# A change to a kernel

A Trainium2 kernel in raw Bass. Each change is traced through the code before it is run; then its result is given, and at the end why.

## The inputs

From the reference program:

~~~python
kernel_name = 'mk_flamingo_gated_d4_seqx_r8_903d22'
~~~

The reference program's inputs, by name, type and shape:

~~~text
x: float32 [32, 128, 128]
itok_S_0_31: int32 [128]
ctx_1024: float32 [32, 128, 128]
mask_1x1xSxS2_ik0: int32 [1, 1, 128, 128]
g_xattn: float32 [4]
g_ffn: float32 [4]
L0_ffn_phi_w: float32 [2048, 128]
L0_ffn_phi_b: float32 [2048]
L0_ffn_expert_w: float32 [64, 128, 128]
L0_ffn_expert_b: float32 [64, 128]
L1_xattn_Wq: float32 [128, 128]
L1_xattn_bq: float32 [128]
L1_xattn_Wk: float32 [128, 128]
L1_xattn_bk: float32 [128]
L1_xattn_Wv: float32 [128, 128]
L1_xattn_bv: float32 [128]
L1_xattn_Wo: float32 [128, 128]
L1_xattn_bo: float32 [128]
L1_ffn_centroids: float32 [16, 128]
L1_ffn_expert_biases: float32 [16]
L1_ffn_Wr: float32 [16, 128, 128]
L1_ffn_br: float32 [16, 128]
L1_ffn_Ws: float32 [2, 128, 128]
L1_ffn_bs: float32 [2, 128]
L2_ffn_gate_w: float32 [128, 8]
L2_ffn_w1: float32 [8, 128, 512]
L2_ffn_w2: float32 [8, 512, 128]
L3_xattn_Wq: float32 [128, 128]
L3_xattn_bq: float32 [128]
L3_xattn_Wk: float32 [128, 128]
L3_xattn_bk: float32 [128]
L3_xattn_Wv: float32 [128, 128]
L3_xattn_bv: float32 [128]
L3_xattn_Wo: float32 [128, 128]
L3_xattn_bo: float32 [128]
L3_ffn_gate_w: float32 [128, 8]
L3_ffn_gate_b: float32 [8]
L3_ffn_w1: float32 [8, 128, 512]
L3_ffn_b1: float32 [8, 512]
L3_ffn_w2: float32 [8, 512, 128]
L3_ffn_b2: float32 [8, 128]
~~~

## The kernel

This version passes the check below. Parts that the changes do not touch are left out, as marked.

~~~python
import numpy as np
from contextlib import ExitStack
import concourse.bass as bass
from concourse import mybir
F32 = mybir.dt.float32
F32R = mybir.dt.float32r
BF16 = mybir.dt.bfloat16
I32 = mybir.dt.int32
ALU = mybir.AluOpType
ACT = mybir.ActivationFunctionType
AX = mybir.AxisListType
B, S, D = 32, 128, 128
GB = 4
NG = B // GB
GD = GB * D
# ... lines 16 to 18 left out
H, HD = 16, 8
NR = 16
NX, FF = 8, 512
FC = FF // 128
CAP = 32
# ... lines 24 to 27 left out
        self.eng, self.sem, self.base, self.k = eng, sem, 0, 0
    def link(self, ins):
        ins.then_inc(self.sem, 1)
        self.k += 1
        self.eng.wait_ge(self.sem, self.base + self.k)
    def mark(self, ins):
        ins.then_inc(self.sem, 1)
        self.k += 1
        return self.k
    def need(self, k):
        self.eng.wait_ge(self.sem, self.base + k)
# ... lines 39 to 45 left out
class Stage:
# ... lines 47 to 55 left out
    def sb(self, name, shape, dt=F32):
        return self.ctx.enter_context(self.nc.sbuf_tensor(f"{self.name}_{name}", shape, dt))
    def bank(self, name, dt=F32):
        return self.ctx.enter_context(self.nc.psum_tensor(f"{self.name}_{name}", [128, 512], dt))
# ... lines 60 to 66 left out
        self.st, self.p = st, p
        self.xn = [st.sb(f"xn{u}", [128, GB, D]) for u in range(2)]
        self.xnT = [st.sb(f"xnT{u}", [128, GD]) for u in range(2)]
        self.ps = st.bank("frontT")
        self.xn_ready = st.sem("xn_ready")
# ... lines 72 to 75 left out
    def vector(self, eng, n, u, counted=True):
# ... lines 77 to 92 left out
    def scalar(self, eng, n, u, counted=True):
# ... lines 94 to 100 left out
def credit(eng, *pairs):
    for sem, n in pairs:
        eng.sem_inc(sem, n)
# ... lines 104 to 106 left out
        self.st, self.p = st, p
        self.stats = st.sb("bn", [128, GB, 6])
        self.mv = st.sb("mv", [128, 2, GB, 2])
        self.var_ready = st.sem("var_ready")
        self.rstd_done = st.sem("rstd_done")
        self.waited = st.sem("tail_waited")
    def vector(self, eng, n, u, steps, last):
        if last is not None:
            steps.link(last)
        steps.need(self.row_stats(eng, n, u, steps))
        steps.need(self.combine(eng, n, u, steps))
        self.hand_over(eng, n, u)
    def row_stats(self, eng, n, u, steps):
        nc, p = self.st.nc, self.p
        stand(eng, self.waited)
        for j in range(GB):
            ins = nc.vector.bn_stats(self.stats[:, j, :], p.X[:, bass.ds(n * GB + j, 1), :].rearrange("p a d -> p (a d)"))
        return steps.mark(ins)
    def combine(self, eng, n, u, steps):
        eng.wait_ge(self.rstd_done, n + 1)
        stand(eng, self.waited)
        for j in range(GB):
            ins = self.st.nc.vector.bn_aggr(self.mv[:, u, j, :], self.stats[:, j, :])
        return steps.mark(ins)
    def hand_over(self, eng, n, u):
        nc = self.st.nc
        stand(eng, self.waited)
        nc.vector.tensor_copy(self.p.mean[:, bass.ds(n * GB, GB)], self.mv[:, u, :, 0])
        nc.vector.tensor_scalar(self.mv[:, u, :, 1], self.mv[:, u, :, 1], EPS, None, ALU.add)\
            .then_inc(self.var_ready, 1)
    def gpsimd(self, eng, n, u):
        nc, p = self.st.nc, self.p
        eng.wait_ge(self.var_ready, n + 2)
        nc.gpsimd.tensor_tensor(p.rstd[:, bass.ds(n * GB, GB)], self.mv[:, u, :, 1], p.mhalf[:, 0:GB], ALU.pow)\
            .then_inc(self.rstd_done, 1)
def over_groups(eng, body, steps=None, per=0):
# ... lines 143 to 151 left out
def over_groups_skewed(eng, body, steps=None, per=0):
# ... lines 153 to 166 left out
    for rows in (96, 64, 32):
# ... lines 168 to 173 left out
        xn = [st.sb(f"xn{u}", [128, GB, D]) for u in range(2)]
        xnT = st.sb("xnT", [128, B, S])
        wring = [st.sb(f"wring{u}", [128, PB, D]) for u in range(2)]
        yT = st.sb("yT", [128, B, S])
        ctxT = st.sb("ctxT", [128, B, D])
# ... lines 179 to 186 left out
        mh_ready, var_ready, rstd_ready, v_step = st.sem("mh"), st.sem("var"), st.sem("rstd"), st.sem("v_step")
        xn_ready, xT_ps, xT_ready = st.sem("xn_ready"), st.sem("xT_ps"), st.sem("xT_ready")
# ... lines 189 to 336 left out
        self.st, self.size, self.ng = st, size, 512 // size
        self.phiT, self.bias3 = phiT, bias3
        self.banks = [st.bank(f"logits{i}") for i in range(2)]
        self.E = [st.sb(f"E{i}", [128, 512]) for i in range(self.RING)]
# ... lines 341 to 345 left out
        self.exp_done = st.sem("exp_done")
# ... lines 347 to 350 left out
    def bank(self, w):
        return self.banks[w % 2]
# ... lines 353 to 385 left out
    def gpsimd(self, eng, k, w):
        e = self.grouped(w)
        eng.wait_ge(self.inverse_done, k + 1)
        self.st.nc.gpsimd.tensor_tensor(e, e, self.r[:, w % 2, :].unsqueeze(2)
                                        .to_broadcast([128, self.ng, self.size]), ALU.mult).then_inc(self.probs_ready, 1)
NQ = NE_L0 // 512
UG = GB * NQ
# ... lines 393 to 411 left out
            def group(n, u, first, more):
                for w in range(UG):
                    soft.vector(v, n * UG + w, w, not (first and w == 0))
                    if w == UG // 2 and more:
                        v.wait_ge(probs_used, n * UG + soft.RING)
                        front.vector(v, n + 1, 1 - u, False)
# ... lines 418 to 427 left out
            def group(n, u, first, more):
                for w in range(UG):
                    soft.scalar_exp(a, n * UG + w, w)
                    if w == UG // 2 and more:
                        if not first:
                            a.wait_ge(soft.logits_ready, n * UG)
                        front.scalar(a, n + 1, 1 - u, False)
# ... lines 435 to 473 left out
        ew_in, tr, v_step, var_ready, rs_ready = st.sem("ew_in"), st.sem("tr"), st.sem("v_step"), st.sem("var"), st.sem("rs")
# ... lines 475 to 539 left out
def stage_b2(nc, p, d, yn, Yt):
    LAG = 3
    with Stage(nc, "B2") as st:
        front, tail = Front(st, p), Tail(st, p)
# ... lines 544 to 548 left out
        v_step = st.sem("v_step")
        ct_moved, ct_used = st.sem("ct_moved"), st.sem("ct_used")
        scratch = nc.dram_tensor("slots_scratch", (NP, NL, 128), F32, kind="Internal").ap()
        put, Yt_in = st.sem("put"), st.sem("Yt_in")
# ... lines 553 to 564 left out
            def group(n, u, first, more):
                for w in range(UG):
                    soft.gpsimd(g, n * UG + w, w)
                    if w == 10 and not first:
                        tail.gpsimd(g, n - 1, 1 - u)
# ... lines 570 to 572 left out
        def _(v):
# ... lines 574 to 581 left out
            def group(n, u, first, more):
                for w in range(UG):
                    soft.vector(v, n * UG + w, w, not (first and w == 0))
                    if w == 4 and more:
                        v.wait_ge(ct_ready, n * UG + soft.RING)
                        front.vector(v, n + 1, 1 - u, False)
                    if w == 8 and not first:
                        finish(n - 1, 1 - u)
# ... lines 590 to 594 left out
        def _(a):
            credit(a, (front.xnT_ready, 1), (ct_moved, 2))
            front.scalar(a, 0, 0, False)
            def move(k, w):
                a.wait_ge(ct_ready, k + 1 + soft.RING)
                a.wait_ge(ct_used, k + 1)
                nc.scalar.activation(CT[w % 2][:], ct_ps[w % 2][:], ACT.Copy).then_inc(ct_moved, 1)
            def group(n, u, first, more):
# ... lines 603 to 614 left out
        def _(t):
            credit(t, (ct_ready, soft.RING), (ct_used, 2))
            front.tensor(t, 0, 0)
            def turn(k, w):
                t.wait_ge(soft.probs_ready, k + 3)
                t.wait_ge(ct_moved, k + 1)
                for c in range(4):
                    ins = nc.tensor.transpose(ct_ps[w % 2][:, c * 128:(c + 1) * 128],
                                              soft.E[w % soft.RING][:, c * 128:(c + 1) * 128], p.ident[:])
                ins.then_inc(ct_ready, 1)
            def combine(k, w, u):
                t.wait_ge(ct_moved, k + 3)
                j, q = w // NQ, w % NQ
                for c in range(4):
                    ins = nc.tensor.matmul(y_ps[u][:, j * 128:(j + 1) * 128], CT[w % 2][:, c * 128:(c + 1) * 128],
                                           Yt[:, 4 * q + c, :], start=(q == 0 and c == 0), stop=(q == 3 and c == 3))
                ins.then_inc(ct_used, 1)
            def group(n, u, first, more):
                t.wait_ge(front.xnT_ready, n + 2)
                for w in range(UG):
# ... lines 635 to 638 left out
                    if w == LAG + 1 and not first:
                        t.wait_ge(tail.var_ready, n)
# ... lines 641 to 644 left out
                    elif not first:
                        combine(k - LAG - 1, w - LAG - 1 + UG, 1 - u)
                    if w == UG // 2 and more:
                        front.tensor(t, n + 1, 1 - u)
            over_groups_skewed(t, group)
            for w in range(UG, UG + LAG + 1):
                if w < UG + LAG:
                    turn((NG - 1) * UG + w - LAG, w - LAG)
                combine((NG - 1) * UG + w - LAG - 1, w - LAG - 1, 1)
# ... lines 654 to 667 stand in the diff
        cT = [st.sb(f"cT{u}", [128, GD]) for u in range(2)]
        wn = ["WqT", "WkT", "WvT", "WoT"] + (["WqrT", "WkrT"] if rope else [])
        W_all = st.sb("W", [128, len(wn), 128])
        W = {k: W_all[:, i, :] for i, k in enumerate(wn)}
        bn = ["bq", "bk", "bv"] + (["bqr", "bkr"] if rope else [])
        bias_all = st.sb("bias", [128, len(bn)])
        bias = {k: bias_all[:, i:i + 1] for i, k in enumerate(bn)}
        if rope:
            tab_all = st.sb("tab", [128, 4, S])
            tab = {k: tab_all[:, i, :] for i, k in enumerate(("cosq", "sinq", "cosk", "sink"))}
        bo, gcb, bvb = st.sb("bo", [128, 128]), st.sb("gcb", [128, 128]), st.sb("bvb", [128, 128])
        mi, mneg = st.sb("mi", [128, 128], I32), st.sb("mneg", [128, 128], BF16)
        t1 = {k: st.sb(f"t1{k}", [128, GD]) for k in "qk"}
        t2 = {k: st.sb(f"t2{k}", [128, GD]) for k in "qk"} if rope else None
# ... lines 682 to 726 stand in the diff
                        sp.dma_start(split_d[k][u][i], part[:].bitcast(F32)).then_inc(s[k + "_put"], 16)
                sp.wait_ge(s["q_put"], (n + 1) * 32)
                for r, i in enumerate((0, 0, 1)):
                    sp.dma_start(QS[u][r * HW:(r + 1) * HW, :, :].bitcast(F32),
                                 split_d["q"][u][i].rearrange("(g p) k -> p g k", g=NHG)).then_inc(s_qin[u], 16)
                sp.wait_ge(s["k_put"], (n + 1) * 32)
                for r, i in enumerate((0, 1, 0)):
                    for h4 in range(NHG):
# ... lines 735 to 753 stand in the diff
                if first:
# ... lines 755 to 960 stand in the diff
                elif use == "v":
                    for j in range(GB):
                        ins = nc.tensor.matmul(bank[:, j * 128:(j + 1) * 128], cT[u][:, j * 128:(j + 1) * 128],
# ... lines 964 to 1045 stand in the diff
    def __init__(self, st, p, name, ne, over_chosen):
        self.st, self.p, self.name, self.ne, self.over_chosen = st, p, name, ne, over_chosen
        self.W = st.sb("rW", [128, ne])
        self.b = st.sb("rb", [128, ne])
        self.L = st.sb("rL", [128, GB, ne + 8])
        self.mr = st.sb("rmr", [128, GB, ne + 8])
        self.top, self.rv = st.sb("rtop", [128, GB, 8]), st.sb("rrv", [128, GB, 8])
        self.E, self.r = st.sb("rE", [128, GB, ne]), st.sb("rr", [128, GB])
        self.G = [st.sb(f"G{u}", [128, GB, ne]) for u in range(2)]
        self.GT = [st.sb(f"GT{u}", [128, 128]) for u in range(2)]
        self.ps = st.bank("route")
# ... lines 1057 to 1060 left out
    def load(self, eng, d):
        eng.dma_start(self.W[:], d[self.name + "_rW"]).then_inc(self.in_, 16)
        eng.dma_start(self.b[:], d[self.name + "_rb"].to_broadcast([128, self.ne])).then_inc(self.in_, 16)
# ... lines 1064 to 1075 left out
    def vector(self, eng, n, u, steps):
        self.choose(eng, n, steps)
        self.weigh(eng, n, u, steps)
# ... lines 1079 to 1110 left out
    def scalar_exp(self, eng, n):
        eng.wait_ge(self.diff, n + 1)
        self.st.nc.scalar.activation(self.E[:], self.E[:], ACT.Exp).then_inc(self.exp, 1)
    def tensor_turn(self, eng, n, u):
        eng.wait_ge(self.G_ready, n + 1)
        stand(eng, self.turn_waited)
        self.st.nc.tensor.transpose(self.ps[0:GB * self.ne, 128:256], self.G[u][:].rearrange("p a e -> p (a e)"),
                                    self.p.ident[:]).then_inc(self.GT_ps, 1)
# ... lines 1119 to 1122 left out
def stage_l1_ffn(nc, p, d):
    NO = NR // 2
    with Stage(nc, "F1") as st:
        front, tail = Front(st, p), Tail(st, p)
# ... lines 1127 to 1136 left out
        s = {k: st.sem(k) for k in ("w_in", "blk_in", "zeroed", "v_step", "ws_ready", "e_ready", "even_used", "odd_used",
                                    "odd_added", "odd_taken")}
# ... lines 1139 to 1166 left out
            steps = Steps(v, s["v_step"])
# ... lines 1168 to 1273 left out
def stage_l2_attn(nc, p, d):
    SCALE = float(np.sqrt(D // 16))
    with Stage(nc, "A2") as st:
        tail = Tail(st, p)
        cT, cN = st.sb("cT", [128, B, S]), st.sb("cN", [128, B, D])
        negm, sums = st.sb("negm", [128, 2, GB]), st.sb("sums", [128, 4, GB])
        xn, xnT, E, PT = ([st.sb(f"{k}{u}", [128, GD]) for u in range(2)] for k in ("xn", "xnT", "E", "PT"))
        front = st.bank("front")
        sc, pt, po = ([st.bank(f"{k}{u}") for u in range(2)] for k in ("sc", "pt", "po"))
# ... lines 1283 to 1299 left out
            steps = Steps(v, s["v_step"])
# ... lines 1301 to 1321 left out
                    nc.vector.tensor_copy(PT[t % 2][:], pt[t % 2][:]).then_inc(s["pt_moved"], 1)
                if scored:
                    steps.need(top)
                    nc.vector.tensor_scalar(negm[:, u1, :], negm[:, u1, :], SCALE, None, ALU.mult).then_inc(s["max_ready"], 1)
# ... lines 1326 to 1405 left out
def stage_l2_ffn(nc, p, d, gate):
    NP2 = B // 2
    SL = NX * CAP
    HB = B // 2
    RW = B * NX // 128
    NQ2 = 2 * NX
    PUT = NX + 1
    HP = NP2 // 2
    with Stage(nc, "F2") as st:
        tail = Tail(st, p)
        xn = st.sb("xn", [128, B, D])
        rot = [st.sb(f"rot{i}", [128, GD]) for i in range(2)]
        xg = st.sb("xg", [128, B, SL])
# ... lines 1419 to 1422 left out
        iota, upper = st.sb("iota", [128, 2 * SL]), st.sb("upper", [128, 128])
        W = st.sb("W", [128, NX])
# ... lines 1425 to 1427 left out
        PT = [st.sb(f"PT{i}", [128, S]) for i in range(RW)]
# ... lines 1429 to 1460 left out
            steps = Steps(v, s["v_step"])
# ... lines 1462 to 1546 left out
            def take(i):
                a.wait_ge(s["gathered"], i + 1)
                nc.scalar.activation(xg[:, 2 * i:2 * i + 2, :], gb[i % 2][:].rearrange("p (a c) -> p a c", a=2), ACT.Copy)\
                    .then_inc(s["xg_ready"], 1)
# ... lines 1551 to 1667 left out
def stage_l3_ffn(nc, p, d, name, gate, out):
    with Stage(nc, name) as st:
# ... lines 1670 to 1672 left out
        w1hi, w1lo = (st.sb(f"w1{k}", [128, NX, FF], F32R) for k in ("hi", "lo"))
        w2 = st.sb("w2", [128, NX, FC, 128])
        xhi, xlo = ([st.sb(f"x{k}{u}", [128, GD], F32R) for u in range(2)] for k in ("hi", "lo"))
# ... lines 1676 to 1682 left out
        s = {k: st.sem(k) for k in ("w_in", "blk_in", "zeroed", "v_step", "h_ps", "h_ready", "y_ready", "y_used",
                                    "init_ready", "init_used", "w1_in0", "w1_in1", "w2_in1", "w1_split", "x_split", "x_new", "stored")}
# ... lines 1685 to 1707 left out
            steps = Steps(v, s["v_step"])
# ... lines 1709 to 1776 left out
        def _(t):
# ... lines 1778 to 1797 left out
            def group(n, u, first, more):
# ... lines 1799 to 1828 left out
                t.sem_inc(front.xnT_used, 1)
                t.sem_inc(front.xn_used, 1)
# ... lines 1831 to 1833 left out
def stage_out(nc, p, out):
    with Stage(nc, "O") as st:
# ... lines 1836 to 1838 left out
        def _(sp):
            sp.dma_start(out, p.X[:]).then_inc(stored, 16)
# ... lines 1841 to 1843 left out
def build(nc, d, out, layers=range(1, 9)):
    ctx = ExitStack()
    with ctx:
        p = P()
        def sb(name, shape, dt=F32, at=ctx):
            return at.enter_context(nc.sbuf_tensor(name, shape, dt))
        p.X = sb("X", [128, B, D])
        p.mean, p.rstd, p.mhalf = sb("mean", [128, B]), sb("rstd", [128, B]), sb("mhalf", [128, B])
        p.gate, p.ident = sb("gate", [128, 8]), sb("ident", [128, 128])
        p.ident16 = sb("ident16", [128, 128], BF16)
# ... lines 1854 to 1865 left out
        p.KS = [sb(f"KS{u}", [3 * HW, NHG, NHG, GD], F32R) for u in range(2)]
# ... lines 1867 to 1874 left out
        if 7 in layers:
            stage_attn(nc, p, d, "L3", 3, False, 3 not in layers)
        if 8 in layers:
            stage_l3_ffn(nc, p, d, "F3", 7, out)
        else:
            stage_out(nc, p, out)
def attn_layouts(name, n, c, w, rope):
# ... lines 1882 to 1889 stand in the diff
    inv = (1.0 / 10000.0 ** (np.arange(half, dtype=np.float32) / half)).astype(np.float32)
    ang = np.arange(S, dtype=np.float32)[None, :] * inv[:, None]
    cos, sin = np.cos(ang).astype(np.float32), np.sin(ang).astype(np.float32)
    cos = np.tile(np.concatenate([cos, cos]), (H, 1))
    sin = np.tile(np.concatenate([-sin, sin]), (H, 1))
    sc = np.float32(HD ** -0.5)
    return {"rope": np.ascontiguousarray(np.stack([cos * sc, sin * sc, cos, sin], axis=1))}
def layouts(x, itok_S_0_31, ctx_1024, mask_1x1xSxS2_ik0, g_xattn, g_ffn, **w):
    c = np.ascontiguousarray
    n = lambda a: np.asarray(a)
    return {
# ... lines 1901 to 1917 left out
        "iota": np.tile(np.arange(1, CAP + 1, dtype=np.float32), 2 * NX).reshape(1, 2 * NX * CAP),
# ... lines 1919 to 1937 left out
~~~

## The check

Each version is built for the chip and then run in the instruction-level simulator with its race detector on. The run must end, and the outputs must be finite and agree with the reference within bounds. A version can fail by a data race, a semaphore race, a deadlock, NaN or inf, wrong values, a read of memory that it has not written, or a refusal by the build. The simulator fills memory that was never written with NaN and refuses most reads of bytes that still belong to an earlier tile. The race detector takes semaphore waits and drains, with what follows from them, as order. Queue order serves between TensorE's matmuls and transposes, except in the row-tile case below; on another engine it does not order a compute instruction's write after an earlier compute instruction's read, whatever the distance. It also counts as data races, when nothing orders them, two engines on one PSUM bank and 32-partition quadrant, reads included; two matmuls from different row tiles of one tiling mode into one bank and quadrant; and two Pool instructions in which different Q7 cores both read or both write the same 16 partitions, the cores being counted from each operand's start partition. A wait on an engine's compute instruction covers its earlier compute instructions. Most reads of SBUF or PSUM bytes last written under another tensor's name are refused, padding included.

## Change 1, to the kernel above

~~~diff
--- before.py
+++ after.py
@@ -654,14 +654,23 @@
 NHG = 4
 HW = NHG * HD
 def stage_attn(nc, p, d, name, gate, rope, first):
-    PRJ = 6 if rope else 4
-    AUX = PRJ + 2
-    LAST = (NG - 1) * AUX + PRJ + 2
     uses = ["x", "q", "qr", "k", "kr", "v"] if rope else ["x", "q", "k", "v"]
     PUT = {"x": 1, "q": 3, "qr": 4, "k": 5, "kr": 6, "v": 7}
     TAKE = {"x": 2, "q": 4, "qr": 5, "k": 6, "kr": 7, "v": 9}
-    def project_base(n, first):
-        return 2 + PRJ if first else n * AUX + PRJ
+    OUT_PUT, OUT_TAKE = 9, 11
+    TURN, ATTEND, DIVIDE = 2, 4, 6
+    NU = NG * UG
+    turn_of = {("const", 0): 0}
+    for use in uses:
+        turn_of[use, 0] = len(turn_of)
+    for n in range(NG):
+        for w in range(UG):
+            for use in uses:
+                if n + 1 < NG and PUT[use] == w:
+                    turn_of[use, n + 1] = len(turn_of)
+            if n and w == OUT_PUT:
+                turn_of["out", n - 1] = len(turn_of)
+    turn_of["out", NG - 1] = len(turn_of)
     with Stage(nc, name) as st:
         xn = [st.sb(f"xn{u}", [128, GB, D]) for u in range(2)]
         xnT = st.sb("xnT", [128, GD])
@@ -682,45 +691,55 @@
         hi = {k: st.sb(f"{k}hi", [128, GD], F32R) for k in "qk"}
         lo = {k: st.sb(f"{k}lo", [128, GD], F32R) for k in "qk"}
         QS = [st.sb(f"QS{u}", [3 * HW, NHG, GD], F32R) for u in range(2)]
-        VZ = [st.sb(f"VZ{u}", [128, GB, H * HW]) for u in range(2)]
-        negm = st.sb("negm", [128, 2, NHG])
-        sums = st.sb("sums", [128, 2, GB * H])
+        VZ = [st.sb(f"VZ{u}", [128, GB, NHG * 128]) for u in range(2)]
+        OZ = st.sb("OZ", [128, NHG * 128])
+        negm = st.sb("negm", [128, 4, NHG])
         E = [st.sb(f"E{i}", [128, 512]) for i in range(4)]
-        PT = [st.sb(f"PT{i}", [128, 512]) for i in range(2)]
-        R = st.sb("R", [128, GD])
-        rT, OT = st.sb("rT", [128, GD]), st.sb("OT", [128, GD])
+        PT = [st.sb(f"PT{i}", [128, 512]) for i in range(3)]
+        rinv = [st.sb(f"rinv{i}", [128, 128]) for i in range(2)]
+        OT = [st.sb(f"OT{u}", [128, GD]) for u in range(2)]
         tail = Tail(st, p)
         aux = [st.bank(f"aux{i}") for i in range(2)]
         sc = [st.bank(f"sc{i}") for i in range(2)]
         pt = [st.bank(f"pt{i}") for i in range(2)]
-        po = [st.bank(f"po{i}") for i in range(2)]
+        pp = [st.bank(f"pp{i}") for i in range(2)]
         s = {k: st.sem(k) for k in (
-            "w_in", "c_in0", "c_in1", "v_step", "xn_ready", "aux_full", "aux_free",
-            "q_split", "k_split", "q_put", "k_put", "sc_ready", "max_ready",
-            "pt_ready", "pt_moved", "av_done", "v_ready", "const_ready", "zeroed", "VZ_zeroed", "q_sum", "k_sum", "q_hi", "k_hi", "R_ready", "OT_ready", "exp_one")}
+            "w_in", "c_in0", "c_in1", "v_step", "xn_ready", "aux_full", "aux_free0", "aux_free1",
+            "q_split", "k_split", "q_put", "k_put", "q_taken", "k_taken", "q_sum", "k_sum", "q_hi", "k_hi",
+            "sc_ready", "max_ready", "sub_done", "exp_done", "pt_ready", "pt_moved", "av_done", "inv_done",
+            "OT_ready", "v_ready", "const_ready", "zeroed", "VZ_zeroed")}
         s_qin = [st.sem(f"q_in{u}") for u in range(2)]
         s_kin = [st.sem(f"k_in{u}") for u in range(2)]
         NW = 5 if rope else 4
         split_d = {k: [nc.dram_tensor(f"{name}_{k}split{u}", (2, 128, GD), F32, kind="Internal").ap() for u in range(2)]
                    for k in "qk"}
-        def qcount(n, u):
-            return (n - u) * (8 * 3) + 16 * 3
-        def kcount(n, u):
-            return (n - u) * (8 * 3 * NHG) + 16 * 3 * NHG
+        def need_bank(eng, a):
+            if a >= 2:
+                eng.wait_ge(s[f"aux_free{a % 2}"], a // 2)
+        def free(a):
+            return s[f"aux_free{a % 2}"]
+        def diagonal(t, at):
+            return bass.AP(t.tensor, at, [t.ap[0], [HW, NHG], [128 + HD, NHG], [1, HD]])
         block = st.block()
         @block.sync
         def _(sp):
-            def load_ctx(n, u):
-                sp.dma_start(cT[u][:].rearrange("p (a d) -> p a d", a=GB), d["ctxT"][:, bass.ds(n * GB, GB), :])\
-                    .then_inc(s["c_in0"] if u == 0 else s["c_in1"], 16)
-            load_ctx(0, 0)
+            def load_ctx(n):
+                sp.dma_start(cT[n % 2][:].rearrange("p (a d) -> p a d", a=GB), d["ctxT"][:, n * GB:(n + 1) * GB, :])\
+                    .then_inc(s[f"c_in{n % 2}"], 16)
+            load_ctx(0)
             sp.dma_start(W_all[:], d[f"{name}_W"]).then_inc(s["w_in"], 16)
             sp.dma_start(bias_all[:], d[f"{name}_b"]).then_inc(s["w_in"], 16)
             if rope:
                 sp.dma_start(tab_all[:], d["rope"]).then_inc(s["w_in"], 16)
             sp.dma_start(bo[:], d[f"{name}_bo"].to_broadcast([128, 128])).then_inc(s["w_in"], 16)
             sp.dma_start(mi[:], d[f"{name}_mask"]).then_inc(s["w_in"], 16)
-            def spread(n, u):
+            load_ctx(1)
+            def spread(n):
+                u = n % 2
+                if n >= 2:
+                    sp.wait_ge(s["sc_ready"], (n - 1) * UG)
+                    sp.wait_ge(s_qin[u], 16 * 3 * (n // 2))
+                    sp.wait_ge(s_kin[u], 16 * 3 * NHG * (n // 2))
                 for k in "qk":
                     sp.wait_ge(s[k + "_split"], n + 1)
                     for i, part in enumerate((hi[k], lo[k])):
@@ -735,19 +754,13 @@
                         sp.dma_start(p.KS[u][r * HW + h4 * HD:r * HW + (h4 + 1) * HD, :, h4, :].bitcast(F32),
                                      split_d["k"][u][i].rearrange("(g h p) k -> h p g k", g=NHG, h=NHG)[h4])\
                             .then_inc(s_kin[u], 16)
-            load_ctx(1, 1)
-            sp.wait_ge(s["zeroed"], 1)
-            spread(0, 0)
-            sp.wait_ge(s["zeroed"], 2)
-            with sp.Fori(0, NG // 2 - 1) as i:
-                for u in range(2):
-                    n = i * 2 + u
-                    sp.wait_ge(s["aux_full"], n * AUX + PRJ + 2)
-                    load_ctx(n + 2, u)
-                    sp.wait_ge(s["av_done"], n * UG + 2)
-                    spread(n + 1, 1 - u)
-            sp.wait_ge(s["av_done"], (NG - 2) * UG + 2)
-            spread(NG - 1, 1)
+            for n in range(NG):
+                if n < 2:
+                    sp.wait_ge(s["zeroed"], n + 1)
+                spread(n)
+                if n + 2 < NG:
+                    sp.wait_ge(s["aux_full"], turn_of["v", n] + 1)
+                    load_ctx(n + 2)
         @block.gpsimd
         def _(g):
             def zero(u):
@@ -755,206 +768,203 @@
                     nc.gpsimd.memset(p.KS[u][:].bitcast(F32), 0.0).then_inc(s["zeroed"], 1)
                 else:
                     g.sem_inc(s["zeroed"], 1)
-            def split(n, a0):
+            def split(n):
                 for k in "qk":
                     if rope:
-                        g.wait_ge(s["aux_free"], a0 + (5 if k == "k" else 3) + 2)
+                        g.wait_ge(s[k + "_taken"], n + 1)
                         nc.gpsimd.tensor_tensor(t1[k][:], t1[k][:], t2[k][:], ALU.add).then_inc(s[k + "_sum"], 1)
                     g.wait_ge(s[k + "_hi"], n + 1)
                     nc.gpsimd.tensor_tensor(lo[k][:], t1[k][:], hi[k][:].bitcast(F32), ALU.subtract)\
                         .then_inc(s[k + "_split"], 1)
-            def group(n, u, first_group, more):
-                if more:
-                    split(n + 1, project_base(n, first_group))
-                if not first_group:
-                    tail.gpsimd(g, n - 1, 1 - u)
             zero(0)
-            split(0, 2)
+            split(0)
             zero(1)
             credit(g, (tail.rstd_done, 2))
-            over_groups_skewed(g, group)
-            tail.gpsimd(g, NG - 1, 1)
+            for n in range(NG):
+                if n + 1 < NG:
+                    split(n + 1)
+                if n:
+                    tail.gpsimd(g, n - 1, (n - 1) % 2)
+            tail.gpsimd(g, NG - 1, (NG - 1) % 2)
         @block.vector
         def _(v):
             steps = Steps(v, s["v_step"])
-            credit(v, (s["aux_free"], 2), (tail.var_ready, 1), (s["pt_moved"], 2), (s["OT_ready"], 2))
-            def normalise(n, u):
+            credit(v, (tail.var_ready, 1))
+            def normalise(n):
                 for j in range(GB):
                     b = n * GB + j
-                    ins = nc.vector.tensor_scalar(xn[u][:, j, :], p.X[:, bass.ds(b, 1), :].rearrange("p a d -> p (a d)"),
-                                                  p.mean[:, bass.ds(b, 1)], p.rstd[:, bass.ds(b, 1)],
+                    ins = nc.vector.tensor_scalar(xn[n % 2][:, j, :], p.X[:, b, :], p.mean[:, b:b + 1], p.rstd[:, b:b + 1],
                                                   ALU.subtract, ALU.mult)
                 ins.then_inc(s["xn_ready"], 1)
-            normalise(0, 0)
+            normalise(0)
             for u in range(2):
                 nc.vector.memset(VZ[u][:], 0.0).then_inc(s["VZ_zeroed"], 1)
+            steps.link(nc.vector.memset(OZ[:], 0.0))
+            nc.vector.memset(diagonal(OZ[:], OZ[:].offset), 1.0)
             v.wait_ge(s["w_in"], 16 * NW)
             nc.vector.tensor_scalar(mneg[:], mi[:], 0.0, NEG, ALU.is_equal, ALU.mult)
             steps.link(nc.vector.tensor_copy(bvb[:], bias["bv"][:].to_broadcast([128, 128])))
             v.sem_inc(s["const_ready"], 1)
-            def upper(k, n, a0):
-                if not (isinstance(n, int) and n == 0):
-                    v.wait_ge(s[k + "_put"], n * 32)
-                if rope:
-                    v.wait_ge(s[k + "_sum"], n + 1)
-                else:
-                    v.wait_ge(s["aux_free"], a0 + uses.index(k) + 3)
-                nc.vector.tensor_copy(hi[k][:], t1[k][:]).then_inc(s[k + "_hi"], 1)
-            def take(use, i, n, u, a0):
-                bank = aux[i % 2]
-                v.wait_ge(s["aux_full"], a0 + i + 1)
+            def take(use, n):
+                u, a = n % 2, turn_of[use, n]
+                bank = aux[a % 2]
+                v.wait_ge(s["aux_full"], a + 1)
                 if use == "x":
-                    nc.vector.tensor_copy(xnT[:], bank[:]).then_inc(s["aux_free"], 1)
+                    nc.vector.tensor_copy(xnT[:], bank[:]).then_inc(free(a), 1)
                 elif use == "v":
-                    if not (isinstance(n, int) and n < 2):
-                        v.wait_ge(s["av_done"], (n - 1) * UG + 2)
+                    if n >= 2:
+                        v.wait_ge(s["av_done"], (n - 1) * UG)
+                    else:
+                        v.wait_ge(s["VZ_zeroed"], 2)
                     for j in range(GB):
                         vz = VZ[u][:, j, :]
-                        diag = bass.AP(vz.tensor, vz.offset, [vz.ap[0], [NHG * HW, NHG], [HW + HD, NHG], [1, HD]])
-                        ins = nc.vector.tensor_copy(diag, bank[:, j * 128:(j + 1) * 128]
-                                                    .rearrange("p (g h d) -> p g h d", g=NHG, h=NHG))
+                        ins = nc.vector.tensor_copy(diagonal(vz, vz.offset), bank[:, j * 128:(j + 1) * 128]
+                                                    .rearrange("p (t g d) -> p t g d", t=NHG, g=NHG))
                     steps.link(ins)
                     v.sem_inc(s["v_ready"], 1)
-                    v.sem_inc(s["aux_free"], 1)
-                elif rope:
+                    v.sem_inc(free(a), 1)
+                else:
                     k = use[0]
-                    dst, table = (t2[k], "sin" + k) if use[1:] else (t1[k], "cos" + k)
-                    nc.vector.scalar_tensor_tensor(
-                        dst[:].rearrange("p (a s) -> p a s", a=GB), bank[:].rearrange("p (a s) -> p a s", a=GB),
-                        bias["b" + use][:, 0:1], tab[table][:].unsqueeze(1).to_broadcast([128, GB, S]),
-                        ALU.add, ALU.mult).then_inc(s["aux_free"], 1)
-                else:
-                    nc.vector.tensor_scalar(t1[use][:], bank[:], bias["b" + use][:, 0:1],
-                                            HD ** -0.5 if use == "q" else 1.0, ALU.add, ALU.mult)\
-                        .then_inc(s["aux_free"], 1)
-            def maximum(k, w):
+                    if n:
+                        v.wait_ge(s[k + "_split"], n)
+                    if rope:
+                        dst, table = (t2[k], "sin" + k) if use[1:] else (t1[k], "cos" + k)
+                        ins = nc.vector.scalar_tensor_tensor(
+                            dst[:].rearrange("p (a s) -> p a s", a=GB), bank[:].rearrange("p (a s) -> p a s", a=GB),
+                            bias["b" + use][:, 0:1], tab[table][:].unsqueeze(1).to_broadcast([128, GB, S]),
+                            ALU.add, ALU.mult)
+                    else:
+                        ins = nc.vector.tensor_scalar(t1[k][:], bank[:], bias["b" + use][:, 0:1],
+                                                      HD ** -0.5 if use == "q" else 1.0, ALU.add, ALU.mult)
+                    ins.then_inc(free(a), 1)
+                    if use[1:] or not rope:
+                        v.wait_ge(free(a), a // 2 + 1)
+                        v.sem_inc(s[k + ("_taken" if rope else "_sum")], 1)
+            def maximum(k):
                 v.wait_ge(s["sc_ready"], k + 1)
-                nc.vector.tensor_reduce(negm[:, w % 2, :], sc[w % 2][:].rearrange("p (h k) -> p h k", h=NHG),
+                nc.vector.tensor_reduce(negm[:, k % 4, :], sc[k % 2][:].rearrange("p (h k) -> p h k", h=NHG),
                                         AX.X, ALU.max, negate=True).then_inc(s["max_ready"], 1)
-            def move(k, w):
-                v.wait_ge(s["pt_ready"], k + 5)
-                v.wait_ge(s["av_done"], k + 1)
-                nc.vector.tensor_copy(PT[w % 2][:], pt[w % 2][:]).then_inc(s["pt_moved"], 1)
-            def invert(n, u):
-                v.wait_ge(s["exp_one"], ((n + 1) * UG + 2) * NHG)
-                return steps.mark(nc.vector.reciprocal(sums[:, u, :], sums[:, u, :]))
-            def spread_inverse(u, mark):
-                steps.need(mark)
-                nc.vector.tensor_copy(R[:].rearrange("p (h d) -> p h d", d=HD),
-                                      sums[:, u, :].unsqueeze(2).to_broadcast([128, GB * H, HD]))\
-                    .then_inc(s["R_ready"], 1)
-            def take_inverse(a0):
-                v.wait_ge(s["aux_full"], a0 + 1)
-                nc.vector.tensor_copy(rT[:], aux[0][:]).then_inc(s["aux_free"], 1)
-            def divide(n, u, a0):
-                v.wait_ge(s["aux_free"], a0 + 3)
-                v.wait_ge(s["av_done"], (n + 1) * UG + 2)
-                nc.vector.tensor_tensor(OT[:], po[u][:], rT[:], ALU.mult).then_inc(s["OT_ready"], 1)
-            def add_output(n, a0):
-                v.wait_ge(s["aux_full"], a0 + 2)
+            def shift(k):
+                v.wait_ge(s["max_ready"], k + 1)
+                if k >= 4:
+                    v.wait_ge(s["pt_ready"], k - 3)
+                nc.vector.tensor_tensor(E[k % 4][:].rearrange("p (h k) -> p h k", h=NHG),
+                                        sc[k % 2][:].rearrange("p (h k) -> p h k", h=NHG),
+                                        negm[:, k % 4, :].unsqueeze(2).to_broadcast([128, NHG, 128]), ALU.add)\
+                    .then_inc(s["sub_done"], 1)
+            def invert(b):
+                v.wait_ge(s["av_done"], NHG * (b + 1))
+                nc.vector.reciprocal(rinv[b % 2][:], pp[b % 2][:, 128:256]).then_inc(s["inv_done"], 1)
+            def divide(b):
+                n, cols = b // GB, slice((b % GB) * 128, (b % GB + 1) * 128)
+                if b % GB == 0 and n >= 2:
+                    v.wait_ge(s["aux_full"], turn_of["out", n - 2] + 1)
+                v.wait_ge(s["inv_done"], b + 1)
+                nc.vector.tensor_tensor(OT[n % 2][:, cols], pp[b % 2][:, 0:128], rinv[b % 2][:], ALU.mult).then_inc(s["OT_ready"], 1)
+            def add_output(n):
+                a = turn_of["out", n]
+                v.wait_ge(s["aux_full"], a + 1)
                 xg = xgroup(p, n)
-                nc.vector.scalar_tensor_tensor(xg, aux[1][:].rearrange("p (a d) -> p a d", a=GB),
-                                               p.gate[:, gate:gate + 1], xg, ALU.mult, ALU.add)\
-                    .then_inc(s["aux_free"], 1)
-            def add_constant(n, a0):
-                v.wait_ge(s["aux_free"], a0 + 4)
+                nc.vector.scalar_tensor_tensor(xg, aux[a % 2][:].rearrange("p (a d) -> p a d", a=GB),
+                                               p.gate[:, gate:gate + 1], xg, ALU.mult, ALU.add).then_inc(free(a), 1)
+            def add_constant(n):
+                a = turn_of["out", n]
+                v.wait_ge(free(a), a // 2 + 1)
                 xg = xgroup(p, n)
                 return steps.mark(nc.vector.tensor_tensor(xg, xg, gcb[:].unsqueeze(1).to_broadcast([128, GB, D]), ALU.add))
             v.wait_ge(s["aux_full"], 1)
             steps.link(nc.vector.tensor_tensor(gcb[:], aux[0][:, 0:128], bo[:], ALU.add))
-            v.sem_inc(s["aux_free"], 1)
+            v.sem_inc(free(0), 1)
             steps.link(nc.vector.tensor_scalar(gcb[:], gcb[:], p.gate[:, gate:gate + 1], None, ALU.mult))
-            v.wait_ge(s["aux_full"], 2)
-            v.sem_inc(s["aux_free"], 1)
-            for i, use in enumerate(uses):
-                if use == "v":
-                    v.wait_ge(s["VZ_zeroed"], 2)
-                take(use, i, 0, 0, 2)
-                if use in (("qr", "kr") if rope else ("q", "k")):
-                    upper(use[0], 0, 2)
-            def group(n, u, first, more):
-                a0 = project_base(n, first)
-                f0 = a0 + PRJ if more else a0
+            for use in uses:
+                take(use, 0)
+            for n in range(NG):
                 for w in range(UG):
                     k = n * UG + w
-                    if not (first and w < 3):
-                        move(k - 3, (w - 3) % UG)
-                    if more:
+                    b, due = (k - DIVIDE - NHG + 1) // NHG, (k - DIVIDE - NHG + 1) % NHG == 0 and k >= DIVIDE + NHG - 1
+                    if due:
+                        invert(b)
+                    if n + 1 < NG:
                         if w == 0:
-                            normalise(n + 1, 1 - u)
-                        for i, use in enumerate(uses):
+                            normalise(n + 1)
+                        for use in uses:
                             if TAKE[use] == w:
-                                take(use, i, n + 1, 1 - u, a0)
-                        if rope and w == 6:
-                            upper("q", n + 1, a0)
-                        if rope and w == 8:
-                            upper("k", n + 1, a0)
-                    if not first:
-                        if w == 3:
-                            inverse = invert(n - 1, 1 - u)
-                        if w == 10:
-                            take_inverse(f0)
-                        if w == 13:
-                            add_output(n - 1, f0)
-                        if w == 14:
+                                take(use, n + 1)
+                    if n:
+                        if w == OUT_TAKE:
+                            add_output(n - 1)
+                        if w == OUT_TAKE + 1:
                             steps.need(mark)
-                            mark = tail.row_stats(v, n - 1, 1 - u, steps)
-                        if w == 15:
+                            mark = tail.row_stats(v, n - 1, (n - 1) % 2, steps)
+                        if w == OUT_TAKE + 2:
                             steps.need(mark)
-                            tail.hand_over(v, n - 1, 1 - u)
-                    maximum(k, w)
-                    if more:
-                        if not rope and w == 4:
-                            upper("q", n + 1, a0)
-                        if not rope and w == 6:
-                            upper("k", n + 1, a0)
-                    if not first:
-                        if w == 3:
-                            spread_inverse(1 - u, inverse)
-                        if w == 10:
-                            divide(n - 1, 1 - u, f0)
-                        if w == 13:
-                            mark = add_constant(n - 1, f0)
-                        if w == 14:
-                            steps.need(mark)
-                            mark = tail.combine(v, n - 1, 1 - u, steps)
-            over_groups_skewed(v, group, steps, 2 * 5)
-            for w in range(3):
-                move(NG * UG + w - 3, UG + w - 3)
-            spread_inverse(1, invert(NG - 1, 1))
-            take_inverse(LAST)
-            divide(NG - 1, 1, LAST)
-            add_output(NG - 1, LAST)
-            steps.need(add_constant(NG - 1, LAST))
-            tail.vector(v, NG - 1, 1, steps, None)
+                            tail.hand_over(v, n - 1, (n - 1) % 2)
+                    maximum(k)
+                    if due:
+                        divide(b)
+                    if n and w == OUT_TAKE:
+                        mark = add_constant(n - 1)
+                    if n and w == OUT_TAKE + 1:
+                        steps.need(mark)
+                        mark = tail.combine(v, n - 1, (n - 1) % 2, steps)
+                    if k % 2 == 0:
+                        shift(k)
+            for b in range((NU - 1 - DIVIDE - NHG + 1) // NHG + 1, B):
+                invert(b)
+                divide(b)
+            add_output(NG - 1)
+            steps.need(add_constant(NG - 1))
+            tail.vector(v, NG - 1, (NG - 1) % 2, steps, None)
         @block.scalar
         def _(a):
-            def group(n, u, more=True):
+            def upper(k, n):
+                a.wait_ge(s[k + "_sum"], n + 1)
+                if n:
+                    a.wait_ge(s[k + "_put"], n * 32)
+                nc.scalar.activation(hi[k][:], t1[k][:], ACT.Copy).then_inc(s[k + "_hi"], 1)
+            def exponent(k):
+                e = E[k % 4]
+                if k % 2 == 0:
+                    a.wait_ge(s["sub_done"], k // 2 + 1)
+                    nc.scalar.activation(e[:], e[:], ACT.Exp).then_inc(s["exp_done"], 1)
+                    return
+                a.wait_ge(s["max_ready"], k + 1)
+                if k >= 4:
+                    a.wait_ge(s["pt_ready"], k - 3)
+                for h in range(NHG):
+                    ins = nc.scalar.activation(e[:, h * 128:(h + 1) * 128], sc[k % 2][:, h * 128:(h + 1) * 128],
+                                               ACT.Exp, bias=negm[:, k % 4, h:h + 1])
+                ins.then_inc(s["exp_done"], 1)
+            def move(k):
+                a.wait_ge(s["pt_ready"], k + 1)
+                if k >= 3:
+                    a.wait_ge(s["av_done"], k - 2)
+                nc.scalar.activation(PT[k % 3][:], pt[k % 2][:], ACT.Copy).then_inc(s["pt_moved"], 1)
+            upper("q", 0)
+            upper("k", 0)
+            for n in range(NG):
                 for w in range(UG):
                     k = n * UG + w
-                    j, hg = w // NHG, w % NHG
-                    a.wait_ge(s["max_ready"], k + 1)
-                    a.wait_ge(s["pt_ready"], k + 1)
-                    for h in range(NHG):
-                        col = j * H + hg * NHG + h
-                        nc.scalar.activation(E[w % 4][:, h * 128:(h + 1) * 128], sc[w % 2][:, h * 128:(h + 1) * 128],
-                                             ACT.Exp, bias=negm[:, w % 2, h:h + 1],
-                                             accum_out=sums[:, u, col:col + 1]).then_inc(s["exp_one"], 1)
-            over_groups(a, group)
+                    exponent(k)
+                    if k >= TURN:
+                        move(k - TURN)
+                    if n + 1 < NG and w == (7 if rope else 5):
+                        upper("q", n + 1)
+                    if n + 1 < NG and w == (9 if rope else 7):
+                        upper("k", n + 1)
+            for k in range(NU - TURN, NU):
+                move(k)
         @block.tensor
         def _(t):
-            credit(t, (s["av_done"], 2), (s["pt_ready"], 4), (s["exp_one"], 2 * NHG))
             t.wait_ge(s["w_in"], 16 * NW)
             t.wait_ge(s["const_ready"], 1)
-            t.wait_ge(s["aux_free"], 1)
             nc.tensor.matmul(aux[0][:, 0:128], bvb[:], W["WoT"][:], start=True, stop=True).then_inc(s["aux_full"], 1)
-            t.wait_ge(s["aux_free"], 2)
-            nc.tensor.matmul(aux[1][:, 0:128], bvb[:], W["WoT"][:], start=True, stop=True).then_inc(s["aux_full"], 1)
-            def put(use, i, n, u, a0):
-                bank = aux[i % 2]
+            def put(use, n):
+                u, a = n % 2, turn_of[use, n]
+                bank = aux[a % 2]
                 if use == "x":
                     t.wait_ge(s["xn_ready"], n + 1)
-                t.wait_ge(s["aux_free"], a0 + i + 1)
+                need_bank(t, a)
                 if use == "x":
                     for j in range(GB):
                         ins = nc.tensor.transpose(bank[:, j * 128:(j + 1) * 128], xn[u][:, j, :], p.ident[:])
@@ -964,82 +974,78 @@
                                                W["WvT"][:], start=True, stop=True)
                 else:
                     if use == "q":
-                        t.wait_ge(s["aux_free"], a0 + 3)
+                        x = turn_of["x", n]
+                        t.wait_ge(free(x), x // 2 + 1)
                     if use == "k":
-                        t.wait_ge(s["c_in0"] if u == 0 else s["c_in1"], (n - u) * 8 + 16)
+                        t.wait_ge(s[f"c_in{u}"], 16 * (n // 2 + 1))
                     ins = nc.tensor.matmul(bank[:], W[f"W{use}T"][:], (xnT if use[0] == "q" else cT[u])[:],
                                            start=True, stop=True)
                 ins.then_inc(s["aux_full"], 1)
-            def turn_sums(n, a0):
-                t.wait_ge(s["R_ready"], n + 1)
-                t.wait_ge(s["aux_free"], a0 + 1)
+            def output(n):
+                a = turn_of["out", n]
+                t.wait_ge(s["OT_ready"], (n + 1) * GB)
+                need_bank(t, a)
                 for j in range(GB):
-                    ins = nc.tensor.transpose(aux[0][:, j * 128:(j + 1) * 128], R[:, j * 128:(j + 1) * 128], p.ident[:])
+                    ins = nc.tensor.matmul(aux[a % 2][:, j * 128:(j + 1) * 128], OT[n % 2][:, j * 128:(j + 1) * 128],
+                                           W["WoT"][:], start=True, stop=True)
                 ins.then_inc(s["aux_full"], 1)
-            def output(n, a0):
-                t.wait_ge(s["OT_ready"], n + 3)
-                t.wait_ge(s["aux_free"], a0 + 2)
-                for j in range(GB):
-                    ins = nc.tensor.matmul(aux[1][:, j * 128:(j + 1) * 128], OT[:, j * 128:(j + 1) * 128], W["WoT"][:],
-                                           start=True, stop=True)
-                ins.then_inc(s["aux_full"], 1)
-            def scores(k, w, u):
-                j, hg = w // NHG, w % NHG
-                t.wait_ge(s["exp_one"], (k + 1) * NHG)
-                nc.tensor.matmul(sc[w % 2][:], QS[u][:, hg, j * 128:(j + 1) * 128],
-                                 p.KS[u][:, hg, :, j * 128:(j + 1) * 128], start=True, stop=False)
-                nc.tensor.matmul(sc[w % 2][:], p.ident16[:], mneg[:].unsqueeze(1).to_broadcast([128, NHG, 128]),
+            def scores(k):
+                n, j, hg = k // UG, k // NHG % GB, k % NHG
+                if k >= 2:
+                    if k % 2:
+                        t.wait_ge(s["exp_done"], k - 1)
+                    else:
+                        t.wait_ge(s["sub_done"], k // 2)
+                nc.tensor.matmul(sc[k % 2][:], QS[n % 2][:, hg, j * 128:(j + 1) * 128],
+                                 p.KS[n % 2][:, hg, :, j * 128:(j + 1) * 128], start=True, stop=False)
+                nc.tensor.matmul(sc[k % 2][:], p.ident16[:], mneg[:].unsqueeze(1).to_broadcast([128, NHG, 128]),
                                  start=False, stop=True).then_inc(s["sc_ready"], 1)
-            def turn(k, w):
-                t.wait_ge(s["exp_one"], (k + 3) * NHG)
-                t.wait_ge(s["pt_moved"], k + 1)
+            def turn(k):
+                t.wait_ge(s["exp_done"], k + 1)
+                if k >= 2:
+                    t.wait_ge(s["pt_moved"], k - 1)
                 for c in range(NHG):
-                    ins = nc.tensor.transpose(pt[w % 2][:, c * 128:(c + 1) * 128], E[w % 4][:, c * 128:(c + 1) * 128],
+                    ins = nc.tensor.transpose(pt[k % 2][:, c * 128:(c + 1) * 128], E[k % 4][:, c * 128:(c + 1) * 128],
                                               p.ident[:])
                 ins.then_inc(s["pt_ready"], 1)
-            def attend(k, w, u):
-                j, hg = w // NHG, w % NHG
-                t.wait_ge(s["pt_moved"], k + 3)
-                for c in range(NHG):
-                    h = hg * NHG + c
-                    ins = nc.tensor.matmul(po[u][hg * HW:(hg + 1) * HW, j * 128:(j + 1) * 128],
-                                           VZ[u][:, j, h * HW:(h + 1) * HW],
-                                           PT[w % 2][:, c * 128:(c + 1) * 128], start=(c == 0), stop=(c == NHG - 1))
+            def attend(k):
+                n, j, hg = k // UG, k // NHG % GB, k % NHG
+                if k % UG == 0:
+                    t.wait_ge(s["v_ready"], n + 1)
+                b = k // NHG
+                if hg == 0 and b >= 2:
+                    t.wait_ge(s["OT_ready"], b - 1)
+                t.wait_ge(s["pt_moved"], k + 1)
+                for at, weights in ((0, VZ[n % 2][:, j, :]), (128, OZ[:])):
+                    for c in range(NHG):
+                        ins = nc.tensor.matmul(pp[b % 2][c * HW:(c + 1) * HW, at:at + 128],
+                                               weights[:, hg * 128 + c * HW:hg * 128 + (c + 1) * HW],
+                                               PT[k % 3][:, c * 128:(c + 1) * 128], start=(hg == 0 and at == 0),
+                                               stop=(hg == NHG - 1), skip_group_check=True)
                 ins.then_inc(s["av_done"], 1)
-            for i, use in enumerate(uses):
-                put(use, i, 0, 0, 2)
-            def group(n, u, first, more):
-                a0 = project_base(n, first)
-                f0 = a0 + PRJ if more else a0
-                t.wait_ge(s_qin[u], qcount(n, u))
-                t.wait_ge(s_kin[u], kcount(n, u))
+            for use in uses:
+                put(use, 0)
+            for n in range(NG):
+                t.wait_ge(s_qin[n % 2], 16 * 3 * (n // 2 + 1))
+                t.wait_ge(s_kin[n % 2], 16 * 3 * NHG * (n // 2 + 1))
                 for w in range(UG):
                     k = n * UG + w
-                    scores(k, w, u)
-                    if not (first and w < 2):
-                        turn(k - 2, (w - 2) % UG)
-                    if w == 4:
-                        t.wait_ge(s["v_ready"], n + 1)
-                        t.wait_ge(s["OT_ready"], n + 1)
-                    if w >= 4:
-                        attend(k - 4, w - 4, u)
-                    elif not first:
-                        attend(k - 4, w - 4 + UG, 1 - u)
-                    if more:
-                        for i, use in enumerate(uses):
+                    scores(k)
+                    if k >= TURN:
+                        turn(k - TURN)
+                    if k >= ATTEND:
+                        attend(k - ATTEND)
+                    if n + 1 < NG:
+                        for use in uses:
                             if PUT[use] == w:
-                                put(use, i, n + 1, 1 - u, a0)
-                    if not first and w == 8:
-                        turn_sums(n - 1, f0)
-                    if not first and w == 12:
-                        output(n - 1, f0)
-            over_groups_skewed(t, group)
-            for w in range(UG, UG + 4):
-                if w < UG + 2:
-                    turn((NG - 1) * UG + w - 2, w - 2)
-                attend((NG - 1) * UG + w - 4, w - 4, 1)
-            turn_sums(NG - 1, LAST)
-            output(NG - 1, LAST)
+                                put(use, n + 1)
+                    if n and w == OUT_PUT:
+                        output(n - 1)
+            for k in range(NU, NU + ATTEND):
+                if k < NU + TURN:
+                    turn(k - TURN)
+                attend(k - ATTEND)
+            output(NG - 1)
 LOW, TAKEN = -3.0e38, -3.3e38
 class Router:
     STEPS = 9
@@ -1882,8 +1888,12 @@
     wt = lambda k: n(w[f"{name}_xattn_W{k}"])
     bt = lambda k: n(w[f"{name}_xattn_b{k}"])
     rot = np.arange(D).reshape(H, 2, HD // 2)[:, ::-1].reshape(D)
-    return {f"{name}_W": c(np.stack([wt(k).T for k in "qkvo"] + ([wt(k)[rot].T for k in "qk"] if rope else []), axis=1)),
-            f"{name}_b": c(np.stack([bt(k) for k in "qkv"] + ([bt(k)[rot] for k in "qk"] if rope else []), axis=1)),
+    across = np.arange(D).reshape(NHG, NHG, HD).transpose(1, 0, 2).reshape(D)
+    rows = {"q": across, "k": across, "v": np.arange(D), "o": np.arange(D)}
+    return {f"{name}_W": c(np.stack([wt(k)[rows[k]].T for k in "qkvo"]
+                                    + ([wt(k)[rot[across]].T for k in "qk"] if rope else []), axis=1)),
+            f"{name}_b": c(np.stack([bt(k)[rows[k]] for k in "qkv"]
+                                    + ([bt(k)[rot[across]] for k in "qk"] if rope else []), axis=1)),
             f"{name}_bo": c(bt("o").reshape(1, D))}
 def rope_tables():
     half = HD // 2
~~~

### Trace

1. The hunks, in order.
- Hunk 1: constants become `OUT_PUT, OUT_TAKE = 9, 11`, `TURN, ATTEND, DIVIDE = 2, 4, 6`, and `turn_of` numbers the uses of the two `aux` banks.
- Hunk 2: buffers `OZ`, a third `PT`, `rinv`, two `OT`, `negm` with 4 slots; `sums`, `R`, `rT` removed; banks `po` become `pp`; new semaphores; `diagonal`; `sp` unrolled, with waits in `spread`.
- Hunk 3: the tail of the `sp` program.
- Hunk 4: Pool, Vector, Scalar and the first part of Tensor. `upper` and `move` go to ScalarE, even score tiles go through `shift`, and row sums come from ones in `OZ`.
- Hunk 5: Tensor's `output`, `scores`, `turn`, `attend`.
- Hunk 6: host weight rows permuted by `across`.

2. Head order. `across` puts original index (t,g,d) at position (g,t,d), so group hg, block c holds original head 4c+hg. `diagonal` has steps 32, 136, 1: element (t,g,d) goes to 32t+136g+d, at most 96+408+7 = 511 of 512. `attend` takes columns `hg * 128 + c * HW`, so slot 8hg+d of that 32-wide block holds v column 32c+8hg+d, which is head 4c+hg. The output partition is 32c+8hg+d, the natural order that the untouched `o` rows expect. For rope, `rot[across]` is the permutation of the rotated rows, and the tables repeat per head. The values agree.

3. Accumulation in `pp`. Does `start=(hg == 0 and at == 0)` leave the sums at columns 128:256 without a start? For hg=0 the four at=0 matmuls run first, one per quadrant c. The Trainium skill's PSUM page says that a `first_mm` clears the bits of the whole 2 KiB bank in the quadrants written. So the at=128 matmuls find clear bits and overwrite, and hg=1..3 add. Blocks off the diagonal are zero, so each partition gets one head's value and one head's sum; no sum is left zero. The row tile is always K=128; the column tiles 0/32/64/96 are legal. Closed.

4. Reuse of `pp`. Batch b overwrites what b-2 left. `attend` waits `OT_ready >= b-1`, so `divide(b-2)` is complete and `invert(b-2)` before it. `invert(b)` waits `av_done >= 4(b+1)`, the whole batch. The same chain orders the write of `rinv[b % 2]` after the read in `divide(b-2)`. No two engines share the bank.

5. `sc` banks. Even k: PE waits `sub_done >= k//2`, that is shifts 0..k-2. Odd k: `exp_done >= k-1`, exponents 0..k-2, and those waited on `max_ready`. For k=5 the count 4 covers exponent 3, the last reader of `sc[1]`. ScalarE reads `sc[1]` only after the Vector maximum of that tile. Vector alone reads `sc[0]`. No bank conflict.

6. `negm` slots. Can `maximum(k)` overwrite slot k%4 while k-4 is still read? It waits `sc_ready >= k+1`, and `scores(k)` waited for shift k-2 or exponent k-2. Both cover k-4.

7. `E` slots. `shift(k)` and odd `exponent(k)` wait `pt_ready >= k-3`, which is `turn(k-4)`. The even exponent is in place after `sub_done >= k//2+1`; `turn` waits `exp_done >= k+1`. `shift` has one PSUM input and one SBUF input, and waits on its own `max_ready`. Closed.

8. `PT` and `pt`. `move(k)` waits `av_done >= k-2`, so attend k-3 has left slot k%3. `turn(k)` waits `pt_moved >= k-1`, so move k-2 has left the bank. `attend` waits `pt_moved >= k+1`.

9. `aux` turns. With rope: const 0, x 1, q 2, qr 3, k 4, kr 5, v 6. PE issues in exactly the order in which the table is built, with `out` after any put of the same w. Turn a waits `aux_free{a%2} >= a//2`: turn 2 needs 1, given by `v.sem_inc(free(0), 1)` after a link. Can the sequencer increment for `v` overtake an earlier engine increment? `steps.link(ins)` waits first and covers the earlier instructions, so the counts climb in turn order.

10. Q/K split. `take("q", n)` waits `q_split >= n`, which follows Pool's reads of `t1` and, through `q_hi`, ScalarE's. `q_taken` rises only after `free(a)` reaches a//2+1. Without rope that increment is on `q_sum`, which then has no Pool producer. `upper` waits `q_put >= n*32`, both DMAs of each earlier group; this frees `hi`, and `lo` through `q_hi`. Closed for both forms.

11. DMA buffers. `spread(n)`, n>=2, waits `sc_ready >= (n-1)*16`, all scores of group n-2, then 48 and 192 increments per earlier round on `s_qin` and `s_kin`. For n=2 that is 48 and 192, so `QS`, `KS`, the DRAM scratch and the semaphores are idle. `load_ctx(n+2)` waits for v's projection of n, the last reader of `cT`. Each round is complete before the next begins on the same semaphore.

12. `VZ`, `OZ`, `OT`. The `OZ` ones follow a linked zero memset; PE reaches them after `v_ready`, raised after a link that covers them. `VZ` waits `VZ_zeroed >= 2` for n<2, otherwise `av_done >= (n-1)*16`. `divide(b)` at a group's start waits for the output of n-2. `xnT` is rewritten after `aux_full` of the next x, which PE completes after q and qr.

13. Deadlock, middle group n=3, k=48..63. PE at w=3 needs Vector's `take("x")` at w=2, which comes before `maximum(50)` and needs only tile 49. Put k at 5 needs the take at 4; v at 7 needs the take at 6. Scalar's `upper("q")` at w=7 needs Pool's sum, from Vector's take of qr at w=5. Divides: b=11 is due at k=9+44=53, w=5, needing `av_done` 48, PE's attend at w=3. `output(2)` at w=9 needs 12 divides. Each of these waits points back to an earlier slot.

14. Start and end. Prologue: PE's puts alternate with Vector's takes, with nothing needed from ScalarE or Pool (`if n:`). Loop end: (127-9)//4 = 29, so the tail runs b=30 and 31. `attend(124)` needs `OT_ready` 30, given at k=125; the last output needs 32. No step is lost.

15. Statistics tail. `add_constant` marks at w=11, `row_stats` and `combine` come at w=12, `hand_over` at w=13, each after `steps.need(mark)`. `combine` n=2 needs `rstd_done` 3, credit 2 plus group 0. Pool's queue puts `tail.gpsimd(n-1)` after `split(n+1)`, which Vector supplies by w=7.

16. Space. Banks: aux, sc, pt, pp, two each, 8 in all. SBUF growth: +2048 (OZ) +2048 (PT) +1024 (rinv) +2048 (OT) +32 (negm) -4096 (R, rT) -512 (sums) = 2592 bytes; `VZ` stays 8192 each. The total cannot be formed, since global lines are left out, but the printed buffers stay far below 208 KiB. ScalarE writing `F32R` into `hi` and the argument `skip_group_check=True` are the builder points that no printed line proves.

17. Weighing. No race, cycle or wrong index was found. The riskiest new access is the unstarted sum matmul at columns 128:256 in a bank shared with the values; `start=(hg == 0 and at == 0)`, issued first in every quadrant, closes it, and `OT_ready >= b-1` closes the reuse. The forecast is a pass, with a small residue for the builder points.

Verdict before the run: it passes the check (chance of passing: 85 in 100).

### Result

The version passed the check. It also gave the right result on a Trainium2 chip.

## Why change 1 passed

A near version failed with a data race:

~~~text
PsumBankConflict: PSUM bank conflict (core 0): DVE READ(L1_ps) and the earlier PE WRITE(L1_ps) both use PSUM bank 7, partitions 0-31, and nothing orders them: the earlier instruction is PE instruction #2162 and engine DVE is only synchronized with PE instructions through #2139.
Prior Instruction I-10453 :  PE Matmult out=[dt.float32@L1_ps_set+128:[[512, 32], [1, 128]]] in=[dt.float32@L1_PT2_set:[[512, 128], [1, 128]], dt.float32@L1_OZ_set+128:[[512, 128], [1, 32]]] start_tensor_calc=False stop_tensor_calc=False tile_size=(128, 32) tile_position=(0, 0) 
[cut]
~~~

From that version to this one:

~~~diff
--- before.py
+++ after.py
@@ -703,5 +703,5 @@
         sc = [st.bank(f"sc{i}") for i in range(2)]
         pt = [st.bank(f"pt{i}") for i in range(2)]
-        po, ps = st.bank("po"), st.bank("ps")
+        pp = [st.bank(f"pp{i}") for i in range(2)]
         s = {k: st.sem(k) for k in (
             "w_in", "c_in0", "c_in1", "v_step", "xn_ready", "aux_full", "aux_free0", "aux_free1",
@@ -855,5 +855,5 @@
             def invert(b):
                 v.wait_ge(s["av_done"], NHG * (b + 1))
-                nc.vector.reciprocal(rinv[b % 2][:], ps[:, (b % GB) * 128:(b % GB + 1) * 128]).then_inc(s["inv_done"], 1)
+                nc.vector.reciprocal(rinv[b % 2][:], pp[b % 2][:, 128:256]).then_inc(s["inv_done"], 1)
             def divide(b):
                 n, cols = b // GB, slice((b % GB) * 128, (b % GB + 1) * 128)
@@ -861,5 +861,5 @@
                     v.wait_ge(s["aux_full"], turn_of["out", n - 2] + 1)
                 v.wait_ge(s["inv_done"], b + 1)
-                nc.vector.tensor_tensor(OT[n % 2][:, cols], po[:, cols], rinv[b % 2][:], ALU.mult).then_inc(s["OT_ready"], 1)
+                nc.vector.tensor_tensor(OT[n % 2][:, cols], pp[b % 2][:, 0:128], rinv[b % 2][:], ALU.mult).then_inc(s["OT_ready"], 1)
             def add_output(n):
                 a = turn_of["out", n]
@@ -1013,13 +1013,14 @@
                 if k % UG == 0:
                     t.wait_ge(s["v_ready"], n + 1)
-                if hg == 0 and k >= UG:
-                    t.wait_ge(s["OT_ready"], k // NHG - GB + 1)
+                b = k // NHG
+                if hg == 0 and b >= 2:
+                    t.wait_ge(s["OT_ready"], b - 1)
                 t.wait_ge(s["pt_moved"], k + 1)
-                cols = slice(j * 128, (j + 1) * 128)
-                for out, weights in ((po, VZ[n % 2][:, j, :]), (ps, OZ[:])):
+                for at, weights in ((0, VZ[n % 2][:, j, :]), (128, OZ[:])):
                     for c in range(NHG):
-                        ins = nc.tensor.matmul(out[c * HW:(c + 1) * HW, cols],
+                        ins = nc.tensor.matmul(pp[b % 2][c * HW:(c + 1) * HW, at:at + 128],
                                                weights[:, hg * 128 + c * HW:hg * 128 + (c + 1) * HW],
-                                               PT[k % 3][:, c * 128:(c + 1) * 128], start=(hg == 0), stop=(hg == NHG - 1))
+                                               PT[k % 3][:, c * 128:(c + 1) * 128], start=(hg == 0 and at == 0),
+                                               stop=(hg == NHG - 1), skip_group_check=True)
                 ins.then_inc(s["av_done"], 1)
             for use in uses:
~~~

The place most likely to break is PSUM bank sharing between the batch that PE is accumulating and the batch that Vector is reading. In the passing version `pp[b % 2]` gives neighbouring batches different banks. `invert(b)` waits `av_done >= NHG * (b + 1)`, so all four head groups of batch b are done. PE enters that bank again only at batch b+2, where `t.wait_ge(s["OT_ready"], b - 1)`, with that later batch as its `b`, asks for b+1 divides and so covers `divide(b)`, and `divide(b)` itself waits for `inv_done`.

The near version kept all values in one bank, `po`, and all sums in another, `ps`, with a batch per column range. Its `invert(b)` had the same `av_done` wait, but PE was already writing the next batch's columns of `ps`. The message shows this: a DVE read of `L1_ps` against PE's `L1_OZ` matmul at column offset 128, bank 7, partitions 0-31, with DVE synchronized only through #2139 and the write at #2162. The diff shows a single read of `ps`, the reciprocal in `invert`. The write at offset 128 belongs to a batch with `b % GB == 1`, and `invert` of that same batch would have waited for it, so the read is for an earlier batch. The PSUM page states the deciding rule: two engines collide on one bank and 32-partition quadrant, even at disjoint columns.

Putting values and sums in one bank then needs `start=(hg == 0 and at == 0)`: a second start would clear the bits of the value columns.

The trace in hindsight. Steps 3 and 4 decided it: one start per quadrant and batch, and alternate banks with `OT_ready >= b-1`. Step 4 names the hazard of the near version in "No two engines share the bank", though only briefly. The recounts hold: the last `diagonal` element is 511, `(127-9)//4` is 29, the space sum is 2592 bytes. Step 16 left `skip_group_check=True` and the ScalarE write of `F32R` open; the pass settles that the build takes both, and the chip run gave the right result. Step 16's "far below 208 KiB" is said of the printed buffers alone and is loose: they come to about 168 KiB per partition in the rope form. The pass shows that everything fits, left-out globals included, but not by how much.

To carry over. When a change lets VectorE read one finished column range of a PSUM tile while TensorE goes on with the next, check the bank and quadrant, not the columns; and when two accumulations are open at once in one bank, check that only the first matmul in each quadrant starts.
